# A change to a kernel

A Trainium2 kernel in raw Bass. Each change is traced through the code before it is run; then its result is given, and at the end why.

## The inputs

The reference program's inputs, by name, type and shape:

~~~text
x: float32 [4, 512, 256]
ctx_1024: float32 [4, 1024, 256]
mask_1x1xSxS2_ik0: int32 [1, 1, 512, 1024]
L0_attn_w_qkv: float32 [256, 3072]
L0_attn_w_o: float32 [1024, 256]
L0_attn_log_p: float32 [16, 1, 1]
L0_attn_log_a: float32 [16, 1, 1]
L0_attn_w1: float32 [32, 32]
L0_attn_b1: float32 [32]
L0_attn_w2: float32 [32, 16]
L0_attn_b2: float32 [16]
L0_xattn_Wq: float32 [256, 256]
L0_xattn_Wk: float32 [256, 256]
L0_xattn_Wv: float32 [256, 256]
L0_xattn_Wo: float32 [256, 256]
L0_xattn_bo: float32 [256]
L0_ffn_Wq: float32 [256, 512]
L0_ffn_Wk: float32 [256, 512]
L0_ffn_Ws: float32 [256, 40]
L0_ffn_Wd: float32 [256, 40]
L0_ffn_Wv: float32 [5, 256, 64]
L0_ffn_Wo: float32 [5, 64, 256]
L1_attn_W_qkv: float32 [768, 256]
L1_attn_W_o: float32 [256, 256]
L1_xattn_w_q: float32 [256, 256]
L1_xattn_b_q: float32 [256]
L1_xattn_w_k: float32 [256, 256]
L1_xattn_b_k: float32 [256]
L1_xattn_w_v: float32 [256, 256]
L1_xattn_b_v: float32 [256]
L1_xattn_w_o: float32 [256, 256]
L1_xattn_b_o: float32 [256]
L1_ffn_gate_w: float32 [32, 256]
L1_ffn_gate_bias: float32 [32]
L1_ffn_w_gate: float32 [32, 128, 256]
L1_ffn_w_up: float32 [32, 128, 256]
L1_ffn_w_down: float32 [32, 256, 128]
L1_ffn_sh_gate: float32 [256, 256]
L1_ffn_sh_up: float32 [256, 256]
L1_ffn_sh_down: float32 [256, 256]
~~~

## The kernel

This version passes the check below. Parts that the changes do not touch are left out, as marked.

~~~python
import itertools
import numpy as np
import concourse.bass as bass
from concourse import mybir
from contextlib import ExitStack
F32 = mybir.dt.float32
BF16 = mybir.dt.bfloat16
I32 = mybir.dt.int32
U32 = mybir.dt.uint32
ALU = mybir.AluOpType
ACT = mybir.ActivationFunctionType
AX = mybir.AxisListType
P = 128
B, S, DM = 4, 512, 256
NI = S // P
KD = DM // P
CTX = 1024
BANK = 512
NEG = -1e30
MASKED = -float(2 ** 30)
STAGES = "ABCDEF"
# ... lines 22 to 37 left out
class Chain:
    def __init__(self, eng, sem):
        self.eng, self.sem, self.n = eng, sem, 0
    def link(self, ins):
        self.n += 1
        ins.then_inc(self.sem, 1)
        self.eng.wait_ge(self.sem, self.n)
# ... lines 45 to 50 left out
class Steps:
# ... lines 52 to 60 left out
    def end_round(self, sems=()):
        if self.clears:
            clear_all(self.eng, sems)
        self.end()
        while self.k % NBARS:
            self.end()
class Attn16:
# ... lines 68 to 94 left out
    def bank(self, e):
# ... lines 96 to 109 left out
    def slot_order(self):
# ... lines 111 to 113 left out
        order, ends, at = list(tiles[:2 * ns + lead]), [], 2 * ns + lead
# ... lines 115 to 138 left out
ROOM = TOKENS + P
# ... lines 140 to 162 left out
def decoder(nc, io, out, rounds=B):
    ctx = ExitStack()
    with ctx:
        def sb(name, shape, dt=F32):
            return ctx.enter_context(nc.sbuf_tensor(name, shape, dt))
        def sem(name):
            s = ctx.enter_context(nc.semaphore(name))
            counting.append(s)
            return s
        counting = []
        x = sb("x", [P, NI, DM])
        xn = sb("xn", [P, NI, ROW])
        xnT = sb("xnT", [P, KD, S])
        ctxT = sb("ctxT", [P, KD, CTX])
        ident = sb("ident", [P, P])
        identb = sb("identb", [P, P], BF16)
# ... lines 179 to 181 left out
        mneg = sb("mneg", [P, NI, CTX], BF16)
        mnegT = sb("mnegT", [P, CTX // P, S], BF16)
        live = sb("live", [P, S])
        livec = sb("livec", [P, NI])
# ... lines 186 to 190 left out
        cosD = sb("cosD", [P, S])
        sinD = sb("sinD", [P, S])
        boB = sb("boB", [P, DM])
        bvE = sb("bvE", [P, DM])
        boE = sb("boE", [P, DM])
        ones = sb("ones_row", [1, P])
        bqE = sb("bqE", [P, 2])
        bkE = sb("bkE", [P, 2])
        tri = sb("tri", [P, 8, 8])
        moeC = sb("moeC", [P, 3 * NE + 18 + NI])
        earlierb = sb("earlierb", [P, P], BF16)
        onesb = sb("onesb", [P, P], BF16)
# ... lines 203 to 205 left out
        table = sb("table", [P, 2, 2], I32)
        ends = sb("ends", [P, NE], I32)
        gateW = sb("gateW", [P, KD, NE])
# ... lines 209 to 214 left out
        w2A = sb("w2A", [P, 32])
        b1A = sb("b1A", [P, 1])
        cosA = sb("cosA", [P, S])
        sinA = sb("sinA", [P, S])
        WCOLS = 3712
        wbuf = sb("wbuf", [P, 2, WCOLS])
        ps = ctx.enter_context(nc.psum_tensor("ps", [P, 8, BANK], F32))
        bars = [ctx.enter_context(nc.semaphore(f"phase{k}")) for k in range(NBARS)]
        setup_loaded = ctx.enter_context(nc.semaphore("setup_loaded"))
        setup_dve = ctx.enter_context(nc.semaphore("setup_dve"))
        setup_pool_sem = ctx.enter_context(nc.semaphore("setup_pool"))
        setup_pe_sem = ctx.enter_context(nc.semaphore("setup_pe"))
# ... lines 227 to 232 stand in the diff
        dve_chain = sem("dve_chain")
        pool_chain = sem("pool_chain")
        ln_var = sem("ln_var")
        ln_pow = sem("ln_pow")
        ln_xn = sem("ln_xn")
        ln_tr = sem("ln_tr")
        ln_T = sem("ln_T")
# ... lines 240 to 247 left out
        sm = {}
# ... lines 249 to 253 left out
        def scope(fn):
            with ExitStack() as inner:
                return fn(lambda name, shape, dt=F32: inner.enter_context(nc.sbuf_tensor(name, shape, dt)))
        NVAL = 4
        def attn16_mem(sb2):
            m = {}
            m["QS"] = sb2("QS", [P, NH, S], BF16)
            m["KS"] = sb2("KS", [P, NH, CTX], BF16)
            m["VP"] = sb2("VP", [P, CTX // P, NH, 32])
# ... lines 263 to 280 left out
        ORDER = [s for s in "BCDE" if s in STAGES]
# ... lines 282 to 284 left out
        def ln_stats(ch, rows, var, early=()):
# ... lines 286 to 292 left out
        def ln_scaled(dve, ch, rows, powered, n, done, to=xn):
# ... lines 294 to 300 left out
        def add_residual(stage, i, start):
            nc.tensor.matmul(y_tile(ps, stage, i), ident[:, :], x[:, i, :], start=start, stop=False, skip_group_check=(stage != "C"))
        def ln_dve(dve, ch, n, before):
            if before == "A":
                ln_stats(ch, lambda i: x[:, i, :], ln_var, EARLY[before])
                ln_scaled(dve, ch, lambda i: x[:, i, :], ln_pow, n, ln_xn, xnB)
# ... lines 307 to 309 left out
            ln_scaled(dve, ch, rows, ln_pow, n, ln_xn)
# ... lines 311 to 323 left out
        def next_pe(pe, k, bank):
            pe.wait_ge(next_xn, NI)
            for i in range(NI):
                last = nc.tensor.transpose(ps[:, bank, i * P:(i + 1) * P], MF["xnA"][:, i, k * P:(k + 1) * P], ident[:, :])
            last.then_inc(next_tr, 1)
# ... lines 329 to 337 stand in the diff
                pe.wait_ge(ln_xn, NI * n + i + 1)
                for k in range(KD):
                    last = nc.tensor.transpose(ps[:, k, i * P:(i + 1) * P], rows[:, i, k * P:(k + 1) * P], ident[:, :])
            last.then_inc(ln_tr, 1)
        def ln_act(act, n):
            act.wait_ge(ln_tr, n + 1)
            for k in range(KD):
                last = nc.scalar.activation(xnT[:, k, :], ps[:, k, :], ACT.Copy)
            last.then_inc(ln_T, 1)
        def a16_sp(sp, c):
            m = M16
            g = lambda n: sm[c.name, n]
            sp.dma_start(m["KS"][KR:KST, :, :].rearrange("p h n -> p (h n)").bitcast(mybir.dt.uint16), io["k_unit"].partition_broadcast(3)).then_inc(g("k_ones"), 16)
# ... lines 351 to 363 left out
        def a16_pe(pe, c, n):
            m = M16
            g = lambda s: sm[c.name, s]
            src = ctxT if c.cross else xnT
# ... lines 368 to 370 left out
            wo = wv + KD * DM
# ... lines 372 to 399 left out
            if c.cross:
# ... lines 401 to 406 left out
                pe.wait_ge(ln_T, n + 1)
                for e in (4, 5):
                    project(e)
            else:
# ... lines 411 to 413 left out
                pe.wait_ge(ln_T, n + 1)
# ... lines 415 to 543 left out
            for i in range(NI):
                nc.tensor.matmul(y_tile(ps, c.name, i), m["ON"][3][:, i * P:(i + 1) * P],
                                 W(c.name, wo + 3 * DM, DM), start=False, stop=True, skip_group_check=True).then_inc(g("y_mm"), 1)
        def a16_act(act, c, n):
            m = M16
            g = lambda s: sm[c.name, s]
            def val(e):
# ... lines 551 to 555 left out
                if c.cast_by_act(kind):
                    top = m["QP"][:, 0, t, :] if kind == "q" else m["KP"][:, 0, t, f * BANK:(f + 1) * BANK]
                    if c.masked:
                        nc.scalar.activation(top, ps[:, c.bank(e), :], ACT.Identity, bias=bkE[:, t:t + 1]).then_inc(g("cast"), 1)
                    else:
                        nc.scalar.activation(top, ps[:, c.bank(e), :], ACT.Copy).then_inc(g("cast"), 1)
                if c.masked:
                    nc.scalar.activation(o, ps[:, c.bank(e), :], ACT.Identity, bias=(bqE if kind == "q" else bkE)[:, t:t + 1]).then_inc(g("val"), 1)
                else:
                    nc.scalar.activation(o, ps[:, c.bank(e), :], ACT.Copy).then_inc(g("val"), 1)
            def values(j):
                act.wait_ge(g("v_mm"), j + 1)
                nc.scalar.activation(m["VP"][:, 2 * j:2 * j + 2, :, 0:HD],
                                     ps[:, 6 + j % 2, :].rearrange("p (j h d) -> p j h d", j=2, d=HD), ACT.Copy).then_inc(g("v_up"), 1)
# ... lines 570 to 580 left out
            def row(h):
                act.wait_ge(g("m_mm"), h + 1)
                nc.scalar.activation(m["QS"][KR:KST, h, :], ps[KR:KST, 7, :], ACT.Copy).then_inc(g("m_row"), 1)
# ... lines 584 to 594 left out
            def gather(t):
                for mp, j in c.pairs_at(t):
                    if j == c.nj - 1:
                        act.wait_ge(g("pv"), t + 1)
                        r = 64 * (mp % 2)
                        nc.scalar.activation(m["OT"][r:r + 64, mp // 2, :], ps[r:r + 64, 6, :], ACT.Copy).then_inc(g("o_up"), 1)
# ... lines 601 to 612 left out
        def a16_dve(dve, ch, c):
# ... lines 614 to 640 left out
            def maximum(k):
                _, h, e = c.slots[k]
                i, f, w = c.s_tiles[e]
                if c.masked:
                    nc.vector.tensor_tensor_reduce(ps[:, k % SLOTS, 0:w], ps[:, k % SLOTS, 0:w], mneg[:, i, f:f + w], 1.0, NEG, ALU.add, ALU.max,
                                                   m["mx"][:, h % 2, i, f // BANK:f // BANK + 1]).then_inc(g("slot_free"), 1)
# ... lines 647 to 658 left out
            for k, slot in enumerate(c.slots):
# ... lines 660 to 664 left out
                elif slot[0] == "den":
# ... lines 666 to 669 left out
                    nc.vector.tensor_copy(m["rqs"][:, :, :, :], spread(m["rq"][:, :, :], 3, [P, NI, 4, 32])).then_inc(g("recip"), 1)
# ... lines 671 to 676 left out
                if c.name in x_biased and k == c.tile_slot[NH - 1, c.ns - 1]:
                    bo = boB if c.name == "B" else boE
                    nc.vector.tensor_tensor(x[:, :, :], x[:, :, :], spread(bo[:, :], 1, [P, NI, DM]), ALU.add).then_inc(x_biased[c.name], 1)
# ... lines 680 to 690 left out
        def spread(ap, axis, shape):
            return ap.unsqueeze(axis).broadcast_to(shape)
# ... lines 693 to 752 left out
        def c_pe(pe, _, n, st):
# ... lines 754 to 756 left out
            pe.wait_ge(ln_T, n + 1)
# ... lines 758 to 857 left out
        def c_act(act, _, n, st):
# ... lines 859 to 862 left out
            for i in range(NI):
                act.wait_ge(g("xv_mm"), i + 1)
                nc.scalar.activation(m["xv"][:, i, :], ps[:, 1 + i, 0:320], ACT.Copy).then_inc(g("xv_up"), 1)
            for x, e in enumerate(C_TILES):
                act.wait_ge(g("qk_mm"), x + 1)
                nc.scalar.activation(m["qk"][:, e, :], ps[:, 5 + x % 3, :], ACT.Copy, scale=CW ** -0.5 if e < 4 else 1.0).then_inc(g("qk_up"), 1)
            def up(s):
                q, i = divmod(s, NI)
                for e in range(2):
# ... lines 872 to 874 left out
                    nc.scalar.activation(m["PT"][:, q % 2, e, :, i * P:(i + 1) * P],
                                         ps[:, 4 + e, :].rearrange("p (j q) -> p j q", j=NI), ACT.Copy).then_inc(g("pt_up"), 1)
# ... lines 877 to 916 left out
                    ch.link(nc.gpsimd.tensor_tensor(t, m["at"][:, q % 2, :, :].rearrange("p i (h k) -> p i h k", h=2), pick, ALU.mult))
# ... lines 918 to 923 left out
        def c_dve(dve, ch, n, st):
# ... lines 925 to 939 left out
            nc.vector.tensor_tensor(m["sg"][:, :, :], m["sg"][:, :, :], mk, ALU.mult).then_inc(g("gated"), 1)
            dve.wait_ge(g("gated"), 1)
            def maximum(s):
                for e in range(2):
                    x = 2 * s + e
                    dve.wait_ge(g("s_mm"), x + 1)
                    nc.vector.tensor_reduce(m["nm"][:, x:x + 1], ps[:, 2 * (s % 2) + e, :], AX.X, ALU.max, negate=True).then_inc(g("negm"), 1)
# ... lines 947 to 955 left out
                return nc.vector.tensor_tensor(m["at"][:, q % 2, i, :].rearrange("p (h k) -> p h k", h=2),
                                               ps[:, 6 + q % 2, i * P:(i + 1) * P].rearrange("p (h k) -> p h k", h=2),
                                               spread(m["rden"][:, i, 2 * q:2 * q + 2], 2, [P, 2, CW]), ALU.mult)
# ... lines 959 to 1015 left out
        padded, zeroed, experts_in = setup_loaded, setup_act, setup_dve
# ... lines 1017 to 1051 left out
        ahead = sem("ahead")
        ahead_x = sem("ahead_x")
        def load_next_x(sp, b, signal):
            sp.dma_start(M1["x"][:, :, :], io["x"][bass.ds(b, 1), :, :].rearrange("o (t p) d -> p (o t) d", p=P)).then_inc(signal, 16)
        def load_ahead(sp, b, x_signal, signal):
            load_next_x(sp, b, x_signal)
            sp.dma_start(M1["w"][:, :, :], io["wA"].rearrange("(k p) c -> p k c", p=P)).then_inc(signal, 16)
            sp.dma_start(M1["wo"][:, :, :], io["woA"].rearrange("(k p) c -> p k c", p=P)).then_inc(signal, 16)
        def f_sp(sp, b, last):
            for e in range(NSH):
                sp.dma_start(MF["w"][:, e, :], io["wF"][e]).then_inc(w_in[e], 16)
            if last:
                load_experts(sp, [e for e in range(NE) if e not in LATE])
            else:
                load_ahead(sp, b + 1, ahead_x, ahead)
                sp.wait_ge(ahead, 2 * 16)
                sp.wait_ge(ahead_x, 16)
        def logits(bank):
# ... lines 1070 to 1073 left out
            last.then_inc(sm["F", "lg_mm"], 1)
        def ranks(pe, m, bank):
            pe.wait_ge(sm["F", "chosen"], 1)
# ... lines 1077 to 1082 left out
            last.then_inc(sm["F", "rank_mm"], 1)
        def f_pe(pe, last_round):
            m = MF
            g = lambda s: sm["F", s]
            pe.wait_ge(ln_T, STAGES.index("F"))
# ... lines 1088 to 1113 left out
        def gate_scores(act, m, bank):
            act.wait_ge(sm["F", "lg_mm"], 1)
            nc.scalar.activation(m["sc"][:, :, :], ps[:, bank, 0:NI * NE].rearrange("p (i e) -> p i e", i=NI), ACT.Exp,
                                 scale=-1.0).then_inc(sm["F", "lg_exp"], 1)
# ... lines 1118 to 1128 left out
        def product(dve, e):
            dve.wait_ge(sm["F", "silu"], e + 1)
            nc.vector.tensor_tensor(MF["gu"][:, e, :], MF["si"][:, e, :], ps[:, 2 + e, :], ALU.mult).then_inc(sm["F", "gu"], 1)
        def gate_choice(dve, ch, m, beside=lambda e: None):
# ... lines 1133 to 1135 left out
            dve.wait_ge(g("lg_exp"), 1)
# ... lines 1137 to 1163 left out
        def gate_slots(dve, ch, m, bank, read=()):
            key = m["key"][:, :, :]
            dve.wait_ge(sm["F", "rank_mm"], 1)
# ... lines 1167 to 1170 left out
            for signal in read:
                last.then_inc(signal, 1)
# ... lines 1173 to 1177 left out
        def f_dve(dve, ch, last_round):
# ... lines 1179 to 1186 left out
            for h in range(2):
                rows = x[:, 2 * h:2 * h + 2, :]
                dve.wait_ge(sm["F", "down"], h + 1)
# ... lines 1190 to 1226 left out
        def load_experts(sp, group):
            for e in group:
                sp.dma_start(MG["W"][:, e, :], io["wF"][NSH + e]).then_inc(sm["G", "late_in"] if e in LATE else experts_in, 16)
        def zero_sums(sp):
            sp.dma_start(sums[0][TOKENS:ROOM, :], io["nil"][TOKENS:ROOM, :]).then_inc(zeroed, 16)
            for r in range(1, NACC):
                sp.dma_start(sums[r], io["nil"]).then_inc(zeroed, 16)
        def pad_experts(sp):
            sp.dma_start(slot_rows[NE * ROOM:NE * ROOM + P, :], io["padrows"][0:P, :]).then_inc(padded, 16)
            for e in range(NE):
                end = sp.value_load(ends[0:1, e:e + 1], min_val=ROOM * e, max_val=ROOM * e + TOKENS - S)
                sp.dma_start(slot_rows[bass.ds(end, GROWN), :], io["padrows"]).then_inc(padded, 16)
        def g_sp(sp):
# ... lines 1240 to 1242 left out
            sp.wait_ge(padded, 16 * (NE + 1))
# ... lines 1244 to 1246 left out
            for b in range(NBLOCK):
# ... lines 1248 to 1251 left out
                at = sp.value_load(table[b % P:b % P + 1, 1, b // P:b // P + 1], min_val=0, max_val=NE * ROOM // P)
                sp.dma_start(x_block(b), by_block[bass.ds(at, 1), :, :].rearrange("o p d -> p (o d)")).then_inc(g(f"x_in{b % RX}"), 16)
# ... lines 1254 to 1262 left out
        def g_pool(pool):
# ... lines 1264 to 1267 left out
            pool.wait_ge(zeroed, 16 * NACC)
# ... lines 1269 to 1274 left out
        def g_pe(pe):
# ... lines 1276 to 1293 left out
            def turn_h(b):
# ... lines 1295 to 1297 left out
                nc.tensor.transpose(ps[:, 4 + b % 2, 0:P], m["h"][:, b % RH, :], ident[:, :]).then_inc(g("ht_mm"), 1)
# ... lines 1299 to 1307 left out
            pe.wait_ge(experts_in, 16 * (NE - len(LATE)))
# ... lines 1309 to 1323 left out
        def g_act(act):
            g = lambda s: sm["G", s]
            m = MG
            for b in range(-AHEAD_T, NBLOCK):
                t, u = b + AHEAD_T, b + AHEAD_U
                if t < NBLOCK:
# ... lines 1330 to 1332 left out
                    nc.scalar.activation(m["xT"][:, t % RT, :, :], ps[:, t % 2, 0:DM].rearrange("p (k c) -> p k c", k=KD), ACT.Copy).then_inc(g("xt_up"), 1)
                if b >= 0:
# ... lines 1335 to 1337 left out
                    nc.scalar.activation(m["hT"][:, b % 2, :], ps[:, 4 + b % 2, 0:P], ACT.Copy).then_inc(g("ht_up"), 1)
# ... lines 1339 to 1343 left out
        def g_dve(dve):
# ... lines 1345 to 1353 left out
            part, at, second = (w[:, 28 * NE + 2 * k:28 * NE + 2 * k + 2] for k in range(3))
# ... lines 1355 to 1383 left out
            nc.vector.tensor_scalar(table[:, 1, :], at, NE * ROOM / P, None, ALU.min).then_inc(g("tables"), 1)
# ... lines 1385 to 1414 left out
        A_UP, A_DOWN, A_TURN = 0, 4, 6
        WARM_EXP, WARM_LOAD = 9, 14
# ... lines 1417 to 1425 left out
        M2 = scope(a1_mem)
# ... lines 1427 to 1440 left out
        M1 = M2
# ... lines 1442 to 1444 left out
        def fin(c):
            if c < SMALL:
                return M2["fin"][:, c % 4, :]
            half = (c - SMALL) % 2 * (CH_MAX // 2)
            return M2["fin"][:, (c - SMALL) // 2, half:half + CH_MAX // 2]
# ... lines 1450 to 1462 left out
        VALUES_AT = [[0, 0], [0, 0, 1, 1], [0, 0, 1, 1, 2, 2, 3, 3], [0, 1, 2, 3, 4, 4, 5, 5]]
        def turn_banks():
            after = [[] for _ in range(NU + 4)]
            for c in range(NCHUNK):
# ... lines 1467 to 1471 left out
                if TILE_END[i] == c:
                    at = [units[-1] + 1 + d for d in VALUES_AT[i]]
                    for v, u in enumerate(at):
                        after[u].append(("values", i, v))
                    after[at[-1] + 1].append(("out", i, 0))
            order = [u for us in after for u in us]
            return order, [sum(len(us) for us in after[:n]) for n in range(NU + 5)]
        DOWN_FIRST = [FIRST[c + 1] - 1 for c in range(NCHUNK - 1) if FIRST[c + 1] == LAST[c + 1]]
        EXP_GAPS = [LAST[c] + 1 for c in range(1, SMALL)]
# ... lines 1481 to 1491 stand in the diff
                sp.wait_ge(g("s_up"), NI * hq + k + 1)
                rows = sk[i].rearrange("(u h) (q j) -> h q u j", u=AU, q=AQ)
                for hh in range(4):
                    sp.dma_start(rows[4 * hq + hh], M2["Ss"][i][:, hh * L:(hh + 1) * L]).then_inc(g(f"out{i}"), 16)
# ... lines 1496 to 1500 left out
                    sp.dma_start(fin(c)[:, 0:R * L // 2], sk[i][:, r * L:r * L + R * L // 2]).then_inc(g(loaded(c)), 16)
                    sp.dma_start(fin(c)[:, R * L // 2:R * L], sk[i][:, r * L + R * L // 2:(r + R) * L]).then_inc(g("fin_half"), 16)
                else:
                    sp.dma_start(fin(c)[:, 0:R * L], sk[i][:, r * L:(r + R) * L]).then_inc(g(loaded(c)), 16)
# ... lines 1505 to 1513 stand in the diff
            stored(2)
            load(2)
            store(NI - 1, 3)
# ... lines 1517 to 1525 left out
        def a_pe(pe, gated):
            g = lambda s: sm["A", s]
            m = M2
# ... lines 1529 to 1539 left out
            def values(e):
# ... lines 1541 to 1545 left out
                for k in range(KD):
                    last = nc.tensor.matmul(ps[:, 4 + e % 4, :], xnTA[:, k, i * P:(i + 1) * P],
                                            m["w"][:, k, 2 * HW + f * BANK:2 * HW + (f + 1) * BANK], start=(k == 0), stop=(k == KD - 1))
                last.then_inc(g("v_mm"), 1)
            def scores(hq, k):
                i = A_TI[k]
                if k == 0:
                    pe.wait_ge(g("qk_up"), 2 * (hq + 1))
                if hq or k:
                    pe.wait_ge(g("s_up"), NI * hq + k)
# ... lines 1556 to 1615 left out
            def turn(y, c, k):
# ... lines 1617 to 1620 left out
                for q in range(4):
                    last = nc.tensor.transpose(ps[:, A_TURN + y % 2, q * P:(q + 1) * P],
                                               fin(c)[:, (q0 + q) * L + j * P:(q0 + q) * L + (j + 1) * P], ident[:, :])
# ... lines 1624 to 1632 left out
            def out_product(y, i):
                pe.wait_ge(g("bank_up"), BANK_OF["values", i, len(VALUES_AT[i]) - 1] + 1)
                for t in range(KT_A):
                    last = nc.tensor.matmul(ps[:, A_TURN + y % 2, 0:DM], m["OT"][:, t, :], m["wo"][:, t, :], start=(t == 0), stop=(t == KT_A - 1))
# ... lines 1637 to 1639 left out
            if gated:
# ... lines 1641 to 1643 left out
            if gated:
                pe.wait_ge(sm["F", "lg_exp"], 1)
            for hq in range(NI):
                for k in range(NI):
                    scores(hq, k)
                    if hq < 2:
                        project(8 + NI * hq + k)
# ... lines 1651 to 1666 stand in the diff
                else:
                    if k + 1 < NU:
                        up(k + 1)
                    if k < NU:
                        down(k)
                for y in range(BANKS_TO[k], BANKS_TO[k + 1]):
                    if y >= 2:
                        pe.wait_ge(g("bank_up"), y - 1)
                    if y == 1 and gated:
# ... lines 1676 to 1679 left out
                    elif what == "values":
# ... lines 1681 to 1683 left out
        def a_act(act, gated):
            g = lambda s: sm["A", s]
            m = M2
            if gated:
                gate_scores(act, MT, 0)
            for hq in range(NI):
                for k in range(NI):
                    i = A_TI[k]
                    L = (i + 1) * P
                    act.wait_ge(g("s_mm"), NI * hq + k + 1)
                    if hq:
                        act.wait_ge(g(f"out{i}"), 16 * 4 * hq)
                    nc.scalar.activation(m["Ss"][i].rearrange("p (h l) -> p h l", h=4), ps[:, 0:4, 0:L], ACT.Copy,
                                         scale=AW ** -0.5).then_inc(g("s_up"), 1)
                    if hq >= 2:
# ... lines 1699 to 1704 stand in the diff
                for q in range(R):
                    row = fin(c)[:, q * L:(q + 1) * L]
                    nc.scalar.activation(row, row, ACT.Exp, bias=m["nm"][:, c % 4, q:q + 1],
                                         accum_out=m["den"][:, c % 4, q:q + 1]).then_inc(g("exp"), 1)
            for k in range(NU):
# ... lines 1710 to 1715 left out
                for x in range(HALVES[k]):
                    act.wait_ge(g("w1"), HIDDEN_TO[k] + x + 1)
                    nc.scalar.activation(m["hid"][k % 2][:, n * x:n * x + n, 0:w], ps[:, A_UP + n * x:A_UP + n * x + n, 0:w], ACT.Gelu,
                                         bias=b1A[:, 0:1]).then_inc(g("gelu"), 1)
# ... lines 1720 to 1722 left out
        def a_dve(dve, ch, gated):
            g = lambda s: sm["A", s]
            m = M2
            for r in range(8):
# ... lines 1727 to 1732 left out
                nc.vector.tensor_tensor(o1, x1, cosA[:, :], ALU.mult)
                nc.vector.tensor_tensor(t1, x2, sinA[:, :], ALU.mult)
                nc.vector.tensor_tensor(o2, x2, cosA[:, :], ALU.mult)
                nc.vector.tensor_tensor(t2, x1, sinA[:, :], ALU.mult).then_inc(g("rope"), 1)
                dve.wait_ge(g("rope"), r + 1)
                nc.vector.tensor_tensor(o1, o1, t1, ALU.subtract)
                nc.vector.tensor_tensor(o2, o2, t2, ALU.add).then_inc(g("qk_up"), 1)
            dve.wait_ge(x_stored, 16)
            ch.link(nc.vector.tensor_copy(x[:, :, :], m["x"]))
            if gated:
# ... lines 1743 to 1748 stand in the diff
                R, slot = SA_R[i], c % 4
                dve.wait_ge(g("w2"), k + 1)
                for b in range(2):
                    first = q0 + b * R
                    rows = fin(c)[:, first * L:(first + R) * L]
                    nc.vector.tensor_tensor(rows, rows, ps[:, A_DOWN + b, 0:R * L], ALU.add).then_inc(g("mixed"), 1)
# ... lines 1755 to 1773 left out
            for k in range(NU + 4):
# ... lines 1775 to 1780 left out
                for y in range(BANKS_TO[k], BANKS_TO[k + 1]):
                    what, a, b = A_BANKS[y]
                    bank = ps[:, A_TURN + y % 2, :]
                    dve.wait_ge(g("bank_mm"), y + 1)
                    if what == "turn":
                        q, j = A_TURNS[a][b]
                        first = CHUNKS[a][1] + q
                        nc.vector.tensor_copy(m["PT"][CHUNKS[a][0], j][:, first:first + 4, :], bank.rearrange("p (q c) -> p q c", q=4)).then_inc(g("bank_up"), 1)
                    elif what == "values":
                        nt = V_HEADS[a]
                        nc.vector.tensor_copy(m["OT"][:, nt * b:nt * b + nt, :], bank[:, 0:nt * P].rearrange("p (t q) -> p t q", t=nt)).then_inc(g("bank_up"), 1)
                    else:
                        nc.vector.tensor_tensor(x[:, a, :], x[:, a, :], bank[:, 0:DM], ALU.add).then_inc(g("bank_up"), 1)
# ... lines 1794 to 1797 left out
        GATE_SIGNALS = [sm["F", signal] for signal in ("lg_mm", "lg_exp", "chosen", "rank_mm", "gate_chain")] + [ranks_read]
        def ker_mem(sb2):
            m = dict(above=sb2("k_above", [P, 20500]))
            for t in ("lp", "la", "b2", "e", "r"):
                m[t] = sb2("k_" + t, [P, 2])
            m["kt"] = kerA
            m["dist"] = sb2("k_dist", [P, NWIN])
            m["ahead"] = sb2("k_ahead", [P, NWIN])
# ... lines 1806 to 1812 stand in the diff
            nc.gpsimd.affine_select(out=tri[:, :, :], in_=tri[:, :, :], compare_op=ALU.is_ge, fill=0.0,
                                    base=-1, pattern=[[1, 8], [-1, 8]], channel_multiplier=0).then_inc(setup_pool_sem, 1)
            nc.gpsimd.memset(half[:, :], -0.5).then_inc(setup_pool_sem, 1)
            pool.wait_ge(setup_pool_sem, 11)
# ... lines 1817 to 1847 stand in the diff
            pool.wait_ge(setup_pool_sem, 4)
            nc.gpsimd.affine_select(out=ident[:, :], in_=ident[:, :], compare_op=ALU.not_equal, fill=1.0,
                                    base=0, pattern=[[-1, P]], channel_multiplier=1).then_inc(setup_pool_sem, 1)
            sv = selden[:, :].rearrange("p (a b) -> p a b", a=4)
            nc.gpsimd.affine_select(out=sv, in_=sv, compare_op=ALU.not_equal, fill=1.0,
                                    base=-HD, pattern=[[-32, 4], [0, 32]], channel_multiplier=1).then_inc(setup_pool_sem, 1)
            nc.gpsimd.affine_select(out=SU["cf"][:, 0, :], in_=SU["cf"][:, 0, :], compare_op=ALU.is_ge, fill=NEG,
                                    base=0, pattern=[[-1, P]], channel_multiplier=1).then_inc(setup_pool_sem, 1)
            nc.gpsimd.affine_select(out=SU["cf"][:, 1, :], in_=SU["cf"][:, 1, :], compare_op=ALU.is_ge, fill=NEG,
                                    base=0, pattern=[[1, P]], channel_multiplier=-1).then_inc(setup_pool_sem, 1)
            SETUP_MORE["pool"](pool)
        def setup_vector(dve):
            m = MK
            ch = Chain(dve, dve_chain)
            n = [0]
            def link(ins):
                n[0] += 1
                ins.then_inc(kt_dve, 1)
                dve.wait_ge(kt_dve, n[0])
# ... lines 1867 to 1873 stand in the diff
            nc.vector.tensor_copy(caus[:, :], SU["cf"][:, 0, :])
            nc.vector.tensor_copy(causT[:, :], SU["cf"][:, 1, :])
# ... lines 1876 to 1904 stand in the diff
            nc.vector.memset(xn[:, :, DM + 1:ROW], 0.0)
            nc.vector.tensor_copy(xn[:, :, DM], moeC[:, NE + 18:NE + 18 + NI])
            nc.vector.tensor_copy(earlierb[:, :], m["tri"][:, :])
            nc.vector.tensor_copy(taken[:, :], moeC[:, 0:NE])
            dve.wait_ge(kt_ready, 1)
            nc.vector.scalar_tensor_tensor(out=biasA[:, :], in0=m["kt"][:, :], scalar=m["b2"][:, 0:1], in1=m["ahead"][:, :],
                                           op0=ALU.add, op1=ALU.add)
        def setup_pe(pe):
# ... lines 1913 to 1927 stand in the diff
            nc.scalar.activation(m["la"][:, :], m["la"][:, :], ACT.Ln, bias=1.0).then_inc(kt_act, 1)
            act.wait_ge(kt_dve, 4)
            nc.scalar.activation(m["kt"][:, :], m["dist"][:, :], ACT.Ln, bias=1.0, scale=m["r"][:, 1:2]).then_inc(kt_act, 1)
        block = ctx.enter_context(nc.Block())
        def load_weights(sp, s):
            sp.dma_start(W(s, 0, WIDTH[s]), io["w" + s]).then_inc(w_loaded[s], 16)
        @block.sync
        def _(sp):
# ... lines 1936 to 1945 stand in the diff
            def other_stages(b, last):
                for s in STAGES[1:]:
                    if s in CFG:
                        a16_sp(sp, CFG[s])
                    elif s == "F":
# ... lines 1951 to 1954 left out
                    if s in ORDER and ORDER.index(s) + 1 < len(ORDER):
                        load_weights(sp, ORDER[ORDER.index(s) + 1])
# ... lines 1957 to 1963 left out
                st.end_round([s for s in counting if s not in done_by_now])
# ... lines 1965 to 1972 left out
        def _(pool):
# ... lines 1974 to 1976 left out
            st.end_round()
# ... lines 1978 to 2073 left out
def lay_out_more(d, a, ktiles):
    import numpy as np
    wo = a["L0_ffn_Wo"].reshape(320, DM)
# ... lines 2077 to 2107 left out
    d["b1A"] = np.tile(a["L0_attn_b1"], 4).reshape(P, 1)
# ... lines 2109 to 2116 left out
    d["moeC"][:, NE + 18 + NI:] = np.tile(np.arange(NE) * (ROOM // P), 2)
# ... lines 2118 to 2124 left out
def lay_out(i):
# ... lines 2126 to 2138 left out
    mask = a["mask_1x1xSxS2_ik0"][0, 0]
# ... lines 2140 to 2152 left out
def kernel(**inputs):
# ... lines 2154 to 2157 left out
    arrays, io = {}, {}
    for name, a in lay_out(inputs).items():
        arrays[f"in_{name}"] = a
        io[name] = nc.dram_tensor(f"in_{name}", a.shape, _mybir.dt.from_np(a.dtype), kind="ExternalInput").ap()
# ... lines 2162 to 2165 left out
~~~

## The check

Each version is built for the chip and then run in the instruction-level simulator with its race detector on. The run must end, and the outputs must be finite and agree with the reference within bounds. A version can fail by a data race, a semaphore race, a deadlock, NaN or inf, wrong values, a read of memory that it has not written, or a refusal by the build. The simulator fills memory that was never written with NaN and refuses most reads of bytes that still belong to an earlier tile. The race detector takes semaphore waits and drains, with what follows from them, as order. Queue order serves between TensorE's matmuls and transposes, except in the row-tile case below; on another engine it does not order a compute instruction's write after an earlier compute instruction's read, whatever the distance. It also counts as data races, when nothing orders them, two engines on one PSUM bank and 32-partition quadrant, reads included; two matmuls from different row tiles of one tiling mode into one bank and quadrant; and two Pool instructions in which different Q7 cores both read or both write the same 16 partitions, the cores being counted from each operand's start partition. A wait on an engine's compute instruction covers its earlier compute instructions. Most reads of SBUF or PSUM bytes last written under another tensor's name are refused, padding included.

## Change 1, to the kernel above

~~~diff
--- before.py
+++ after.py
@@ -227,6 +227,7 @@
         setup_act = ctx.enter_context(nc.semaphore("setup_act"))
         ctx_loaded = sem("ctx_loaded")
         x_stored = ctx.enter_context(nc.semaphore("x_stored"))
+        kt_dve = ctx.enter_context(nc.semaphore("kt_dve"))
         kt_ready = ctx.enter_context(nc.semaphore("kt_ready"))
         scattered = ctx.enter_context(nc.semaphore("scattered"))
         outputs_stored = ctx.enter_context(nc.semaphore("outputs_stored"))
@@ -329,9 +330,12 @@
         def next_act(act, k, bank):
             act.wait_ge(next_tr, k + 1)
             nc.scalar.activation(xnTA[:, k, :], ps[:, bank, :], ACT.Copy).then_inc(next_T, 1)
-        def keep_warm(count, bank=7):
+        def keep_warm(count, bank=7, masks=True):
             for _ in range(count):
-                nc.tensor.matmul(ps[:, bank, :], identb[:, :], mneg[:, 0, 0:BANK], start=True, stop=True)
+                if masks:
+                    nc.tensor.matmul(ps[:, bank, :], identb[:, :], mneg[:, 0, 0:BANK], start=True, stop=True)
+                else:
+                    nc.tensor.matmul(ps[:, bank, :].rearrange("p (a b) -> p a b", a=BANK // P), identb[:, :], spread(onesb[:, :], 1, [P, BANK // P, P]), start=True, stop=True)
         def ln_pe(pe, n):
             rows = xnB if STAGES[n] == "A" else xn
             for i in range(NI):
@@ -1481,11 +1485,13 @@
         A_BANKS, BANKS_TO = turn_banks()
         BANK_OF = {u: k for k, u in enumerate(A_BANKS)}
         kt_act = ctx.enter_context(nc.semaphore("kt_act"))
-        kt_dve = ctx.enter_context(nc.semaphore("kt_dve"))
         def load_ctx(sp, b):
             sp.dma_start(ctxT[:, :, :], io["ctxT"][bass.ds(b, 1), :, :].rearrange("o (k p) j -> p (o k) j", p=P)).then_inc(ctx_loaded, 16)
         def a_sp(sp, b):
             g = lambda s: sm["A", s]
+            if b == 0:
+                load_later(sp)
+            load_weights(sp, ORDER[0])
             def store(hq, k):
                 i = A_TI[k]
                 L = (i + 1) * P
@@ -1505,9 +1511,15 @@
             for hq in range(NI - 1):
                 for k in range(NI):
                     store(hq, k)
+                if b == 0 and hq < 2:
+                    load_mask(sp, hq)
+                elif b == 0:
+                    load_maskT(sp, 1)
             store(NI - 1, 0)
             store(NI - 1, 1)
             stored(3)
+            if b == 0:
+                sp.wait_ge(later_in, 16 * (len(LATER) + 2))
             load(0)
             load(1)
             store(NI - 1, 2)
@@ -1651,16 +1663,20 @@
                     else:
                         values(NI * (hq - 2) + k)
             pe.wait_ge(g("v_up"), 5)
-            keep_warm(WARM_LOAD, bank=A_DOWN)
+            keep_warm(WARM_LOAD, bank=A_DOWN, masks=gated)
+            if not gated:
+                live_pe(pe, A_DOWN)
             pe.wait_ge(g("s_up"), 4 * NI)
             up(0)
             pe.wait_ge(g("v_up"), 8)
             if gated:
                 ranks(pe, MT, A_TURN + 1)
+            else:
+                pe.wait_ge(live_up, 1)
             for k in range(NU + 4):
                 if k in EXP_GAPS:
                     pe.wait_ge(g("mixed"), 2 * k)
-                    keep_warm(WARM_EXP, bank=A_DOWN)
+                    keep_warm(WARM_EXP, bank=A_DOWN, masks=gated)
                 if k in DOWN_FIRST:
                     down(k)
                     up(k + 1)
@@ -1699,6 +1715,8 @@
                         e = NI * (hq - 2) + k
                         act.wait_ge(g("v_mm"), e + 1)
                         nc.scalar.activation(m["V"][:, e // 2, (e % 2) * BANK:(e % 2 + 1) * BANK], ps[:, 4 + e % 4, :], ACT.Copy).then_inc(g("v_up"), 1)
+            if not gated:
+                live_act(act, A_DOWN)
             def weights(c):
                 _, _, R, L = chunk(c)
                 act.wait_ge(g("negm"), c + 1)
@@ -1743,6 +1761,8 @@
                 gate_ch = Chain(dve, sm["F", "gate_chain"])
                 gate_choice(dve, gate_ch, MT)
                 gate_slots(dve, gate_ch, MT, A_TURN + 1, [ranks_read])
+            else:
+                mask_dve(dve)
             def refined(k):
                 c, q0 = A_UNITS[k]
                 i, r, _, L = chunk(c)
@@ -1806,7 +1826,7 @@
             m["tri"] = sb2("k_tri", [P, P])
             return m
         MK = scope(ker_mem)
-        N_SETUP = 15
+        N_SETUP = 7
         def more_pool(pool):
             nc.gpsimd.memset(tri[:, :, :], 1.0).then_inc(setup_pool_sem, 1)
             pool.wait_ge(setup_pool_sem, 9)
@@ -1817,31 +1837,66 @@
             next_pool(pool)
         SETUP_MORE.update(pool=more_pool)
         def setup_mem(sb2):
-            m = dict(mi=sb2("mi", [P, NI, CTX], I32), dg=sb2("dg", [P, S]), ones=sb2("ones", [P, P]), cf=sb2("cf", [P, 2, P]), mm=sb2("mm", [P, NI]))
-            sb2("xnA_between", [P, 2100])
-            m["mt"] = sb2("mt", [P, CTX // P, S], I32)
-            return m
+            return dict(cf=sb2("cf", [P, 2, P]))
         SU = scope(setup_mem)
-        mask_in, maskT_in, ker_in = ln_tr, ln_T, ln_xn
+        ker_in = ln_xn
         def setup_sp(sp):
             load_next_x(sp, 0, ahead_x)
-            sp.dma_start(SU["mi"][:, :, :], io["mask"].rearrange("(i p) j -> p i j", p=P)).then_inc(mask_in, 16)
+            sp.dma_start(M1["w"][:, :, :], io["wA"].rearrange("(k p) c -> p k c", p=P)).then_inc(ahead, 16)
             for t, n in ((MK["lp"][:, 0:1], "lp"), (MK["lp"][:, 1:2], "la"), (MK["b2"][:, 0:1], "b2"), (MK["dist"], "dist"), (MK["ahead"], "ahead")):
                 sp.dma_start(t if len(n) == 2 else t[:, :], io[n]).then_inc(ker_in, 16)
-            sp.dma_start(M1["w"][:, :, :], io["wA"].rearrange("(k p) c -> p k c", p=P)).then_inc(ahead, 16)
-            for t, n in ((cosA, "cosA"), (sinA, "sinA"), (moeC, "moeC"), (MK["tri"], "tri"), (w2A, "w2A"), (b1A, "b1A"),
-                         (cosD, "cosD"), (sinD, "sinD"), (bqE, "bqE"), (bkE, "bkE")):
+            for t, n in ((moeC, "moeC"), (MK["tri"], "tri")):
                 sp.dma_start(t[:, :], io[n]).then_inc(setup_loaded, 16)
-            sp.dma_start(M1["wo"][:, :, :], io["woA"].rearrange("(k p) c -> p k c", p=P)).then_inc(ahead, 16)
-            sp.wait_ge(ahead, 2 * 16)
+            sp.wait_ge(ahead, 16)
             sp.wait_ge(setup_loaded, N_SETUP * 16)
         def setup_act_queue(act):
-            act.dma_start(SU["mt"][:, :, :], io["maskT"].rearrange("(j p) i -> p j i", p=P)).then_inc(maskT_in, 16)
-            for t, n in ((boB, "boB"), (bvE, "bvE"), (boE, "boE")):
-                act.dma_start(t[:, :], io[n].partition_broadcast(P)).then_inc(setup_loaded, 16)
-            act.dma_start(gateW[:, :, :], io["gateW"].rearrange("(k p) e -> p k e", p=P)).then_inc(setup_loaded, 16)
             act.dma_start(gateB[:, :], io["gateB"].partition_broadcast(P)).then_inc(x_stored, 16)
+            for t, n in ((cosA, "cosA"), (sinA, "sinA"), (w2A, "w2A"), (b1A, "b1A")):
+                act.dma_start(t[:, :], io[n]).then_inc(setup_loaded, 16)
             act.dma_start(w1A[:, :, :], io["w1A"].rearrange("p (a c) -> p a c", a=2)).then_inc(setup_loaded, 16)
+        later_in, mask_in, maskT_in = setup_pe_sem, kt_dve, setup_pool_sem
+        mask_chain, dead_spread, live_mm, live_up = (sm["F", signal] for signal in ("gate_chain", "rank_mm", "lg_mm", "lg_exp"))
+        mask_at = [M2["X"][:, 4 * S * h:4 * S * (h + 1)].bitcast(I32).rearrange("p (i j) -> p i j", i=NI // 2) for h in range(2)]
+        maskT_at = [at.bitcast(I32).rearrange("p (j i) -> p j i", i=S) for at in (ctxT[:, :, :].rearrange("p k j -> p (k j)"), M2["X"][:, 8 * S:12 * S])]
+        dead_rows, dead_ones, least = xnT[:, 0, :], xnT[:, 1, 0:P], xnT[:, 1, P:P + NI]
+        LATER = (("boB", boB), ("bvE", bvE), ("boE", boE), ("cosD", cosD), ("sinD", sinD), ("bqE", bqE), ("bkE", bkE))
+        def load_mask(sp, h):
+            sp.dma_start(mask_at[h], io["mask"][S // 2 * h:S // 2 * (h + 1), :].rearrange("(i p) j -> p i j", p=P)).then_inc(mask_in, 16)
+        def load_maskT(sp, h):
+            sp.dma_start(maskT_at[h], io["maskT"][CTX // 2 * h:CTX // 2 * (h + 1), :].rearrange("(j p) i -> p j i", p=P)).then_inc(maskT_in, 16)
+        def load_later(sp):
+            load_maskT(sp, 0)
+            sp.dma_start(M1["wo"][:, :, :], io["woA"].rearrange("(k p) c -> p k c", p=P)).then_inc(later_in, 16)
+            sp.dma_start(gateW[:, :, :], io["gateW"].rearrange("(k p) e -> p k e", p=P)).then_inc(later_in, 16)
+            for n, t in LATER:
+                sp.dma_start(t[:, :], io[n].partition_broadcast(P) if n[0:2] in ("bo", "bv") else io[n]).then_inc(later_in, 16)
+        def mask_dve(dve):
+            ch = Chain(dve, mask_chain)
+            nc.vector.memset(dead_ones, 1.0)
+            dve.wait_ge(mask_in, 2 * 16)
+            for h in range(2):
+                last = nc.vector.tensor_scalar(mneg[:, NI // 2 * h:NI // 2 * (h + 1), :], mask_at[h], 0.0, MASKED, ALU.is_equal, ALU.mult)
+            ch.link(last)
+            ch.link(nc.vector.tensor_reduce(least, mneg[:, :, :], AX.X, ALU.max))
+            ch.link(nc.vector.tensor_scalar(livec[:, :], least, -1.0, None, ALU.is_ge))
+            for i in range(NI):
+                last = nc.vector.tensor_scalar(dead_rows[:, i * P:(i + 1) * P], ident[:, :], livec[:, i:i + 1], None, ALU.mult)
+            last.then_inc(dead_spread, 1)
+            for i in range(NI):
+                nc.vector.tensor_scalar(mneg[:, i, :], mneg[:, i, :], livec[:, i:i + 1], None, ALU.mult)
+            dve.wait_ge(maskT_in, 2 * 16)
+            for h in range(2):
+                last = nc.vector.tensor_scalar(mnegT[:, CTX // P // 2 * h:CTX // P // 2 * (h + 1), :], maskT_at[h], 0.0, MASKED, ALU.is_equal, ALU.mult)
+            ch.link(last)
+            dve.wait_ge(live_up, 1)
+            for j in range(CTX // P):
+                nc.vector.tensor_tensor(mnegT[:, j, :], mnegT[:, j, :], live[:, :], ALU.mult)
+        def live_pe(pe, bank):
+            pe.wait_ge(dead_spread, 1)
+            nc.tensor.matmul(ps[:, bank, :], dead_ones, dead_rows, start=True, stop=True).then_inc(live_mm, 1)
+        def live_act(act, bank):
+            act.wait_ge(live_mm, 1)
+            nc.scalar.activation(live[:, :], ps[:, bank, :], ACT.Copy).then_inc(live_up, 1)
         def setup_pool(pool):
             for t in (ident, selden, SU["cf"][:, 0, :], SU["cf"][:, 1, :]):
                 nc.gpsimd.memset(t[:, :] if t is ident or t is selden else t, 0.0).then_inc(setup_pool_sem, 1)
@@ -1867,7 +1922,6 @@
             nc.vector.memset(ones[:, :], 1.0)
             for e in range(5):
                 nc.vector.memset(rank5[:, e:e + 1], 5.0 - e)
-            nc.vector.memset(SU["ones"][:, :], 1.0)
             nc.vector.memset(onesb[:, :], 1.0)
             dve.wait_ge(setup_pool_sem, 8)
             nc.vector.tensor_copy(identb[:, :], ident[:, :])
@@ -1876,29 +1930,13 @@
             dve.wait_ge(ahead_x, 16)
             ln_stats(ch, lambda i: M1["x"][:, i, :], next_var)
             ln_scaled(dve, ch, lambda i: M1["x"][:, i, :], next_pow, 0, next_xn, MF["xnA"])
-            dve.wait_ge(mask_in, 16)
-            nc.vector.tensor_scalar(mneg[:, :, :], SU["mi"][:, :, :], 0.0, MASKED, ALU.is_equal, ALU.mult).then_inc(setup_dve, 1)
-            dve.wait_ge(setup_dve, 1)
-            nc.vector.tensor_reduce(SU["mm"][:, :], mneg[:, :, :], AX.X, ALU.max).then_inc(setup_dve, 1)
-            dve.wait_ge(setup_dve, 2)
-            nc.vector.tensor_scalar(livec[:, :], SU["mm"][:, :], -1.0, None, ALU.is_ge).then_inc(setup_dve, 1)
-            dve.wait_ge(setup_dve, 3)
-            for i in range(NI):
-                nc.vector.tensor_scalar(SU["dg"][:, i * P:(i + 1) * P], ident[:, :], livec[:, i:i + 1], None, ALU.mult).then_inc(setup_dve, 1)
-                nc.vector.tensor_scalar(mneg[:, i, :], mneg[:, i, :], livec[:, i:i + 1], None, ALU.mult)
             dve.wait_ge(ker_in, 5 * 16)
             link(nc.vector.tensor_scalar(m["e"][:, :], m["lp"][:, :], -1.0, None, ALU.mult))
             link(nc.vector.tensor_tensor(m["e"][:, :], m["e"][:, :], m["lp"][:, :], ALU.min))
-            dve.wait_ge(maskT_in, 16)
-            nc.vector.tensor_scalar(mnegT[:, :, :], SU["mt"][:, :, :], 0.0, MASKED, ALU.is_equal, ALU.mult).then_inc(setup_dve, 1)
             dve.wait_ge(kt_act, 2)
             link(nc.vector.tensor_scalar(m["r"][:, :], m["lp"][:, :], 0.0, None, ALU.max))
             link(nc.vector.tensor_tensor(m["r"][:, :], m["r"][:, :], m["la"][:, :], ALU.add))
             link(nc.vector.tensor_scalar(m["e"][:, 0:1], m["r"][:, 0:1], -1.0, None, ALU.mult))
-            dve.wait_ge(setup_dve, 4 + NI)
-            dve.wait_ge(setup_act, 1)
-            for j in range(CTX // P):
-                nc.vector.tensor_tensor(mnegT[:, j, :], mnegT[:, j, :], live[:, :], ALU.mult)
             dve.wait_ge(kt_act, 3)
             nc.vector.tensor_scalar(m["kt"][:, :], m["kt"][:, :], m["e"][:, 0:1], None, ALU.mult).then_inc(kt_ready, 1)
             dve.wait_ge(setup_loaded, N_SETUP * 16)
@@ -1913,15 +1951,11 @@
             pe.wait_ge(setup_pool_sem, 11)
             for k in range(KD):
                 next_pe(pe, k, k)
-            pe.wait_ge(setup_dve, 3 + NI)
-            nc.tensor.matmul(ps[:, 2, :], SU["ones"][:, :], SU["dg"][:, :], start=True, stop=True).then_inc(setup_pe_sem, 1)
         def setup_scalar(act):
             m = MK
             setup_act_queue(act)
             for k in range(KD):
                 next_act(act, k, k)
-            act.wait_ge(setup_pe_sem, 1)
-            nc.scalar.activation(live[:, :], ps[:, 2, :], ACT.Copy).then_inc(setup_act, 1)
             act.wait_ge(kt_dve, 2)
             nc.scalar.activation(m["la"][:, :], m["e"][:, :], ACT.Exp).then_inc(kt_act, 1)
             act.wait_ge(kt_act, 1)
@@ -1936,10 +1970,9 @@
             st = Steps(sp, bars, True)
             setup_sp(sp)
             st.end()
-            st.end_round(counting + [padded, zeroed, experts_in, kt_ready])
+            st.end_round(counting + [padded, zeroed, experts_in, kt_ready, kt_dve, setup_pool_sem])
             done_by_now = [ctx_loaded, *x_biased.values(), *w_loaded.values(), *(a for (stage, _), a in sm.items() if stage != STAGES[-1])]
             def first_stage(b):
-                load_weights(sp, ORDER[0])
                 a_sp(sp, b)
                 st.end()
                 clear_all(sp, [x_stored, *GATE_SIGNALS])
~~~

### Trace

1. Hunks in diff order.
 - `kt_dve` is created earlier, beside `kt_ready`.
 - `keep_warm` gains `masks`; its other branch reads `onesb` broadcast to [P, 4, 128].
 - `a_sp` takes `load_weights(sp, ORDER[0])`. With `b == 0` it adds `load_later`, `load_mask`, `load_maskT` and a wait on `later_in`.
 - `a_pe`, `a_act` and `a_dve` gain `live_pe`, `live_act` and `mask_dve` when not gated, on bank `A_DOWN` = 4.
 - `N_SETUP` goes from 15 to 7. `setup_mem` keeps only `cf`. `wo`, `gateW` and seven small tables leave the setup.
 - `setup_vector`, `setup_pe` and `setup_scalar` lose the mask work and bank 2.
 - The end-of-setup clear gains `kt_dve` and `setup_pool_sem`.

2. Setup counts. `setup_loaded` is raised by moeC and tri (2), by cosA, sinA, w2A, b1A (4) and by w1A (1): 7 x 16 = 112 = `N_SETUP * 16`. The former 15 was 10 + 3 + 1 + 1, so the list balances. `ahead` now carries only `M1["w"]`, and the wait is 16. `ker_in` still has 5 transfers for 80. `gateB` still raises `x_stored`, unchanged.

3. Do the removed setup waits leave an order open? The `kt_dve` chain is kept: links 1 and 2 make `e`, ACT waits for 2, and DVE waits for `kt_act` 2 before reading `la`. Links 3 to 5 make `r` and the new `e`. ACT's Ln waits for `kt_dve` 4, which is the complete `r`. The `kt` product waits for `kt_act` 3. None of these leaned on `setup_dve` or `setup_act`. In `setup_pe` the transposes still wait for `next_xn` and `setup_pool_sem` 11, and Pool still makes 11 increments. Closed by those waits.

4. `SU["cf"]` moves to the base of its scope, bytes 0 to 1023. Could it meet `M1["x"]`, `M1["w"]` or `MF["xnA"]`, all live in setup? The old `mi` covered bytes 0 to 16383 of the same scope base and was live beside the same three. The move therefore enters only bytes that were already shared safely with those tensors. Pool writes `cf` before DVE copies it into `caus` and `causT`, after `setup_pool_sem` 8.

5. Reused semaphores. `later_in` = `setup_pe_sem`: its only setup increment went with the bank 2 matmul, so it starts at 0. `mask_in` = `kt_dve` held 5 and `maskT_in` = `setup_pool_sem` held 11. Both are in `st.end_round(counting + [..., kt_dve, setup_pool_sem])`, which follows a `st.end()` and is itself followed by `self.end()`. The waits on the old values lie in the setup, and the new increments start in `a_sp`. The bodies of `end` and `clear_all` are left out, but the same call already clears `kt_ready` and `zeroed`.
 `gate_chain`, `rank_mm`, `lg_mm` and `lg_exp` are borrowed in the ungated round. `clear_all(sp, [x_stored, *GATE_SIGNALS])` after the stage covers all four.

6. `later_in` target: `len(LATER) + 2` = 9, or 144. The transfers are wo, gateW and seven in `LATER`: 9. The test `n[0:2] in ("bo", "bv")` broadcasts boB, bvE and boE only; bqE and bkE give "bq" and "bk" and go plain, as before.
 The wait stands before `load(0)`, so chunk data comes after it. `out_product`, which reads `wo`, follows chunk turns that need loaded chunks. boB, cosD, gateW and the rest are read in later stages, past `st.end()`.

7. Mask transfers, run by hand. `load_maskT(sp, 0)` goes to `ctxT`: 2 x 1024 fp32 = 2048 words against 4 x 512 int32 = 2048. After hq = 0, `load_mask(0)` fills X columns 0 to 2047 (2 x 1024 int32). After hq = 1 it fills 2048 to 4095. After hq = 2, `load_maskT(1)` fills 4096 to 6143. Each of `mask_in` and `maskT_in` gets two transfers, meeting the waits of 32.
 Does PE still read that part of `X`? The last `store(hq, 3)` waits `s_up >= 4*hq + 4`, so ACT has copied the last score of that hq and its PE reads are over. `scores` needs `qk_up` 2*(hq+1), and each of two rope steps writes `o1` and `o2` of S columns: 4*S columns per hq, exactly the slice width. The definition of `X` and the lines naming `o1` are left out; the printed step fits.

8. Is `ctxT` overwritten by `load_ctx` before DVE reads the mask? No call stands among the printed lines of `a_sp` before `load(1)`, nor in `setup_sp`. The call is left out, so the point cannot be followed further.

9. `mask_dve` on DVE. Both halves of `mneg` are written, and `ch.link(last)` waits for the second, which covers the first. The reduce into `least` is linked, then `livec` is linked. The four `dead_rows` products follow and the last raises `dead_spread`, which also covers the memset of `dead_ones`. The in-place `mneg` products come after the linked reduce, so no earlier read is open. `mnegT` is linked, then multiplied by `live` after `live_up`. Dtypes match the removed code: int32 to bf16, a bf16 reduce to fp32, an fp32 pointer scalar. `least`, `dead_ones` and `dead_rows` lie in disjoint columns of `xnT`. Stage A reads `xnTA`, and the later `ln_act` write comes after ACT has waited for `live_mm`.

10. Bank 4. Values e = 0 and 4 use bank 4, and PE waits `v_up` 5 before the warm matmuls, so ACT has read both. `live_pe` overwrites the bank; `live_act` reads it after `live_mm`. The next PE write there is `down(0)`, behind `pe.wait_ge(live_up, 1)`. Between them only `up(0)` and `up(1)` run, at `A_UP` = 0. The Trainium skill's PSUM page makes any two engines on one bank and quadrant collide; here semaphores separate them. The PSUM write is fp32, and `live` is SBUF.

11. Could the new waits form a cycle? PE waits for `dead_spread`, which needs `mask_in` 32, which needs SP past hq = 1, which needs `s_up` 8. All scores and values are issued on PE before that wait. ACT reaches `live_act` after the hq loop, whose `out` waits need SP's stores of hq 0 to 2, none of which depends on DVE's mask work. DVE's wait for `maskT_in` needs `s_up` 12, and its wait for `live_up` needs `live_mm`, issued once `dead_spread` is up. SP's `later_in` wait needs transfers alone. The graph has no cycle.

12. Unwritten reads: the printed `keep_warm` calls in `a_pe` would have read `mneg` before it exists in round 0. Both now take `masks=gated`, and `onesb` is set in setup. The output and moving operand both have 4 x 128 free elements, and `identb` is bf16 like `onesb`. `if b == 0` must agree with `not gated`; the round loop is left out.

13. Weighing: the counts, clears, bank 4 and the DVE order all close. The riskiest new access is the transfer into `M2["X"]` while stage A runs, closed on the PE side by `sp.wait_ge(g("s_up"), NI * hq + k + 1)`. Unseen are the layout of `X`, any other use of its bytes later in stage A, and the place of `load_ctx`. No printed line yields a fault, so the forecast is a pass.

Verdict before the run: it passes the check (chance of passing: 77 in 100).

### Result

The version passed the check.

## Why change 1 passed

A near version failed with a data race:

~~~text
RaceCondition: Single-core race (core 0)
READ(mneg) without proper synchronization with prior op WRITE(mneg) which is DVE instruction #88, but this READ is only synchronized with DVE instructions through #85.
Prior Instruction I-13741 : DVE TensorScalarPtr wait:S[kt_dve]>=32 out=[dt.bfloat16@mneg_set:[[4096, 128], [1, 2048]]] in=[dt.int32@a_X_set:[[8192, 128], [1, 2048]], 0, -1073741824] op0=AluOpType.is_equal reverse0=False op1=AluOpType.mult reverse1=False apply_transpose=False is_tensor_scalar_addr=False is_scalar_tensor_tensor=False is_tensor_tensor_scan=False negate_second_output=False 
[cut]
~~~

From that version to this one:

~~~diff
--- before.py
+++ after.py
@@ -331,7 +331,10 @@
             act.wait_ge(next_tr, k + 1)
             nc.scalar.activation(xnTA[:, k, :], ps[:, bank, :], ACT.Copy).then_inc(next_T, 1)
-        def keep_warm(count, bank=7):
+        def keep_warm(count, bank=7, masks=True):
             for _ in range(count):
-                nc.tensor.matmul(ps[:, bank, :], identb[:, :], mneg[:, 0, 0:BANK], start=True, stop=True)
+                if masks:
+                    nc.tensor.matmul(ps[:, bank, :], identb[:, :], mneg[:, 0, 0:BANK], start=True, stop=True)
+                else:
+                    nc.tensor.matmul(ps[:, bank, :].rearrange("p (a b) -> p a b", a=BANK // P), identb[:, :], spread(onesb[:, :], 1, [P, BANK // P, P]), start=True, stop=True)
         def ln_pe(pe, n):
             rows = xnB if STAGES[n] == "A" else xn
@@ -1661,5 +1664,5 @@
                         values(NI * (hq - 2) + k)
             pe.wait_ge(g("v_up"), 5)
-            keep_warm(WARM_LOAD, bank=A_DOWN)
+            keep_warm(WARM_LOAD, bank=A_DOWN, masks=gated)
             if not gated:
                 live_pe(pe, A_DOWN)
@@ -1674,5 +1677,5 @@
                 if k in EXP_GAPS:
                     pe.wait_ge(g("mixed"), 2 * k)
-                    keep_warm(WARM_EXP, bank=A_DOWN)
+                    keep_warm(WARM_EXP, bank=A_DOWN, masks=gated)
                 if k in DOWN_FIRST:
                     down(k)
~~~

The change moves the writing of `mneg` from the setup into round 0 of stage A, in `mask_dve`. The place most easily missed is a reader that has nothing to do with masks: the warm-up matmul `nc.tensor.matmul(ps[:, bank, :], identb[:, :], mneg[:, 0, 0:BANK], ...)`, whose product is thrown away. Formerly `mneg` was finished before stage A began.

Now the DVE writes it while TensorE is in that stage, and `keep_warm(WARM_LOAD, ...)` stands before `pe.wait_ge(dead_spread, 1)`, the wait that `live_pe` makes on the DVE's mask work. `masks=gated` sends both ungated calls to `onesb`, which `nc.vector.memset(onesb[:, :], 1.0)` fills in the setup.

The near version lacks just that switch. Its message names a READ of `mneg` against DVE instruction #88, the `is_equal` write with `wait:S[kt_dve]>=32`, while the reader is synchronized only through #85. The reader's instruction is cut off, but the differing hunks alter only the two `keep_warm` calls of `a_pe`. The `WARM_EXP` call stands after the waits on `dead_spread` and `mixed`, which cover write #88, so the reader is a matmul of the `WARM_LOAD` group.

The rule comes from the check: the detector takes semaphore waits and drains, with what follows from them, as order. No wait stood between that write and that read.

On a chip. No chip run of this version is shown, and a pass in the simulator leaves that open.

The trace in hindsight. The forecast was right. Step 12 decided it: it found that `keep_warm` "would have read `mneg` before it exists in round 0" and that `masks=gated` removes the read. It framed this as an unwritten read, whereas the near version's run reported a race with the DVE write. Step 13 then ranked the `M2["X"]` transfers as the riskiest access and not this one.

Step 12 is false for one of its two calls: the `WARM_EXP` matmuls stand behind `pe.wait_ge(g("mixed"), 2 * k)`, and the DVE raises `mixed` only after `mask_dve`, so only the `WARM_LOAD` matmuls would have read `mneg` too early. The transfer counts 7, 9 and 5 recount correctly, as does the 2048-word fit.

Steps 5, 7, 8, 12 and 13 named left-out lines: the clear's body, the layout of `X`, the `load_ctx` call and the round loop. The pass settles these for the simulated run only.

To carry over. When the writing of a buffer moves from setup into a later stage, list every reader of it, dummy warm-up matmuls included, and check that each is ordered after the new write by semaphore waits or drains, with what follows from them, or reads something else.
